# A change to a kernel

A Trainium2 kernel in Tile for eight cores. Each change is traced through the code before it is run; then its result is given, and at the end why.

## The inputs

From the reference program:

~~~python
kernel_name = 'mk_conv_preact_d2_conv_nchw384_25aa02'
def setup_float32(seed: int = 0):
    np.random.seed(seed)
    _w = jnp.asarray
    def _rec_inputs():
        import jax
        import jax.numpy as jnp
        _gk = jax.random.key(0)
        x = -0.0001538 + 1 * jax.random.normal(jax.random.fold_in(_gk, 1), (4, 384, 64, 64), jnp.float32)
        return x
    x = _rec_inputs()
    def _L0_conv_setup():
        import jax, jax.numpy as jnp
        import numpy as np
        DIM = 384
        D_STATE = 16
        D_CONV = 4
        EXPAND = 2
        D_INNER = EXPAND * DIM
        DT_RANK = DIM // 16
        B_SZ, H_SP, W_SP = (4, 64, 64)
        def _silu(v):
            return v * jax.nn.sigmoid(v)
        key = jax.random.key(0)
        ks = jax.random.split(key, 12)
        s = lambda k, shape, scale: jax.random.normal(k, shape, dtype=jnp.float32) * scale
        x = jax.random.normal(ks[0], (B_SZ, DIM, H_SP, W_SP), dtype=jnp.float32)
        inputs = {'x': x, 'ln_w': jnp.ones((DIM,), jnp.float32), 'ln_b': jnp.zeros((DIM,), jnp.float32), 'in_proj_w': s(ks[1], (2 * D_INNER, DIM), DIM ** (-0.5)), 'conv_w': s(ks[2], (D_INNER, 1, D_CONV), D_CONV ** (-0.5)), 'conv_b': s(ks[3], (D_INNER,), 0.02), 'x_proj_w': s(ks[4], (DT_RANK + 2 * D_STATE, D_INNER), D_INNER ** (-0.5)), 'dt_w': s(ks[5], (D_INNER, DT_RANK), DT_RANK ** (-0.5)), 'dt_b': s(ks[6], (D_INNER,), 0.5) - 4.0, 'A_log': jnp.log(jnp.broadcast_to(jnp.arange(1, D_STATE + 1, dtype=jnp.float32), (D_INNER, D_STATE))), 'D': jnp.ones((D_INNER,), jnp.float32), 'out_proj_w': s(ks[7], (DIM, D_INNER), D_INNER ** (-0.5))}
        return inputs
    _L0_conv_all = _L0_conv_setup()
    _L0_conv_in = {k: v for k, v in _L0_conv_all.items() if k in ('ln_w', 'ln_b', 'in_proj_w', 'conv_w', 'conv_b', 'x_proj_w', 'dt_w', 'dt_b', 'A_log', 'D', 'out_proj_w', )}
    del _L0_conv_all
    def _L1_conv_setup():
        import jax, jax.numpy as jnp
        import numpy as np
        K, P, S, HEADS = (3, 1, 2, 12)
        key = jax.random.key(0)
        ks = jax.random.split(key, 6)
        B, C, H, W = (8, 384, 64, 64)
        k4h = K ** 4 * HEADS
        return {'x': jax.random.normal(ks[0], (B, C, H, W), jnp.float32), 'attn_w': jax.random.normal(ks[1], (k4h, C), jnp.float32) * 0.02, 'attn_b': jnp.zeros((k4h,), jnp.float32), 'conv_w': jax.random.normal(ks[2], (K * K * C, C), jnp.float32) * np.sqrt(2.0 / (K * K * C)), 'proj_w': jax.random.normal(ks[3], (C, C), jnp.float32) * 0.02, 'proj_b': jnp.zeros((C,), jnp.float32)}
    _L1_conv_all = _L1_conv_setup()
    _L1_conv_in = {k: v for k, v in _L1_conv_all.items() if k in ('attn_w', 'attn_b', 'conv_w', 'proj_w', 'proj_b', )}
    del _L1_conv_all
    return {
        "x": x,
        "L0_conv_ln_w": _L0_conv_in["ln_w"],
        "L0_conv_ln_b": _L0_conv_in["ln_b"],
        "L0_conv_in_proj_w": _L0_conv_in["in_proj_w"],
        "L0_conv_conv_w": _L0_conv_in["conv_w"],
        "L0_conv_conv_b": _L0_conv_in["conv_b"],
        "L0_conv_x_proj_w": _L0_conv_in["x_proj_w"],
        "L0_conv_dt_w": _L0_conv_in["dt_w"],
        "L0_conv_dt_b": _L0_conv_in["dt_b"],
        "L0_conv_A_log": _L0_conv_in["A_log"],
        "L0_conv_D": _L0_conv_in["D"],
        "L0_conv_out_proj_w": _L0_conv_in["out_proj_w"],
        "L1_conv_attn_w": _L1_conv_in["attn_w"],
        "L1_conv_attn_b": _L1_conv_in["attn_b"],
        "L1_conv_conv_w": _L1_conv_in["conv_w"],
        "L1_conv_proj_w": _L1_conv_in["proj_w"],
        "L1_conv_proj_b": _L1_conv_in["proj_b"],
    }
def setup_inputs():
    return {k: jnp.asarray(v).astype(jnp.bfloat16) for k, v in setup_float32(0).items()}
~~~

## The kernel

This version passes the check below. Parts that the changes do not touch are left out, as marked.

~~~python
import numpy as np
import concourse.bass as bass
from concourse import mybir
from concourse.replica_groups import get_cc_xor_peer_info
BF = mybir.dt.bfloat16
F32 = mybir.dt.float32
ALU = mybir.AluOpType
ACT = mybir.ActivationFunctionType
AX = mybir.AxisListType
ET = mybir.EngineType
T = 512
NCH = 8
NS = 16
HEADS = 12
PAIRS = [[0, 1], [2, 3], [4, 5], [6, 7]]
def input_shard_spec():
    return {
        "x": (("core_a", "core_b"), None, None, None),
        "L0_conv_dt_w": ("hbm", None),
        "L0_conv_dt_b": ("hbm",),
        "L0_conv_A_log": ("hbm", None),
        "L0_conv_D": ("hbm",),
        "L0_conv_out_proj_w": (None, "hbm"),
    }
def _bf16(a):
    import ml_dtypes
    return np.asarray(a, dtype=np.float32).astype(ml_dtypes.bfloat16)
def kernel(tc, ins, outs):
# ... lines 29 to 31 left out
    V, S, G, PE = nc.vector, nc.scalar, nc.gpsimd, nc.tensor
# ... lines 33 to 43 left out
    R_d = [nc.dram_tensor(f"red{k}", [128, 8, 3 * T], BF, kind="Internal") for k in range(NCH)]
    D_d = [nc.dram_tensor(f"bdiag{h}", [128, 4, 128, 8], BF, kind="Internal") for h in range(2)]
    X_d = [nc.dram_tensor(f"xdbl{k}", [56, 8, T], BF, kind="Internal") for k in range(NCH)]
    C_d = [nc.dram_tensor(f"cst{k}", [NS, T], BF, kind="Internal") for k in range(NCH)]
    attnT_d = nc.dram_tensor("attnT_d", [128, 3, 972], BF, kind="Internal")
    convT_d = nc.dram_tensor("convT_d", [9, 128, 3, 384], BF, kind="Internal")
    projT_d = nc.dram_tensor("projT_d", [128, 3, 384], BF, kind="Internal")
# ... lines 51 to 54 left out
    v_d = nc.dram_tensor("v_d", [544, 9, 384], BF, kind="Internal")
    at_d = nc.dram_tensor("at_d", [544, 9, 108], BF, kind="Internal")
    X1_d = nc.dram_tensor("x1pad", [384, 68 * 64], BF, kind="Internal")
    with tc.sbuf_pool(name="keep", bufs=1) as keep:
        ident = keep.tile([128, 128], BF, name="ident")
        ones_row = keep.tile([1, 128], BF, name="ones_row")
        V.memset(ones_row[:], 1.0)
        onesm = keep.tile([128, 128], BF, name="onesm")
        V.memset(onesm[:], 1.0)
        onesf = keep.tile([128, 128], F32, name="onesf")
        V.memset(onesf[:], 1.0)
        gmask = keep.tile([128, 3, 384], BF, name="gmask")
        flags = keep.tile([128, 4], F32, name="flags")
        st2 = keep.tile([128, 3, NCH, 6], F32, name="st2")
        hbuf = keep.tile([128, 48, 512], BF, name="hbuf")
        hflat = hbuf[:].rearrange("p a f -> p (a f)")
        convT = hflat[:, 0:10368].rearrange("p (t k o) -> p t k o", t=3, k=9)
        attnT = hflat[:, 10752:13668].rearrange("p (t o) -> p t o", t=3)
        projT = hflat[:, 13668:14820].rearrange("p (t o) -> p t o", t=3)
        xf = hflat[:, 14848:21568].rearrange("p (t r w) -> p t r w", t=3, r=35)
        attnb = keep.tile([1, 972], BF, name="attnb")
        projb32 = keep.tile([128, 3], F32, name="projb32")
        imask = keep.tile([128, 14], F32, name="imask")
        mv2 = keep.tile([128, 3, 2], F32, name="mv2")
        e2 = keep.tile([128, 3, 2, 1], F32, name="e2")
        s2 = keep.tile([128, 3], F32, name="s2")
        b2 = keep.tile([128, 3], F32, name="b2")
        def gn_sums(pool, psum, e, nq, tag):
            es = pool.tile([128, 3, 2, 3, nq], BF, name=f"es_{tag}")
            er = pool.tile([128, 3, 2, nq], F32, name=f"er_{tag}")
# ... lines 85 to 88 left out
            gp = psum.tile([128, 512], F32, name="m")
# ... lines 90 to 96 left out
        def gn_coeffs(pool, gp, nq, inv, s, b, tag):
            g = pool.tile([128, 3, 2], F32, name=f"g_{tag}")
            V.tensor_reduce(g[:], gp[:, 0:18 * nq].rearrange("p (c a b) -> p c a b", c=3, a=2), axis=AX.X, op=ALU.add)
            V.tensor_scalar(g[:], g[:], inv, None, ALU.mult)
            var = pool.tile([128, 3], F32, name=f"var_{tag}")
            V.tensor_tensor(var[:], g[:, :, 0], g[:, :, 0], ALU.mult)
            V.tensor_tensor(var[:], g[:, :, 1], var[:], ALU.subtract)
            V.tensor_scalar(var[:], var[:], 0.0, 1e-5, ALU.max, ALU.add)
            S.activation(var[:], var[:], ACT.Sqrt)
            V.reciprocal(s, var[:])
            V.scalar_tensor_tensor(b, g[:, :, 0], -1.0, s, ALU.mult, ALU.mult)
        with tc.sbuf_pool(name="mw", bufs=1) as mw, tc.sbuf_pool(name="ma", bufs=2) as ma, \
                tc.psum_pool(name="psm", bufs=2) as psm:
            inT = mw.tile([128, 3, 768], BF, name="inT")
            wb = mw.tile([128, 6], F32, name="wb")
            xpT = mw.tile([128, 3, 56], BF, name="xpT")
            dtT = mw.tile([24, 384], BF, name="dtT")
            outT = mw.tile([128, 3, 384], BF, name="outT")
            cdiag = mw.tile([128, 3, 4, 128], BF, name="cdiag")
            convb = mw.tile([128, 3], F32, name="convb")
            dtb = mw.tile([128, 3], F32, name="dtb")
            aneg = mw.tile([128, 3, NS], F32, name="aneg")
            anegT = mw.tile([128, NS, 3], F32, name="anegT")
            ddiag = mw.tile([128, 3, 128], BF, name="ddiag")
            fident = mw.tile([128, 128], BF, name="fident")
            sb1 = mw.tile([128, 6], F32, name="sb1")
            rstd = mw.tile([128, 32], BF, name="rstd")
            coef = mw.tile([128, 3, 3, 2], BF, name="coef")
            bsum = mw.tile([128, 2], F32, name="bsum")
# ... lines 126 to 128 left out
            lnsum = mw.tile([128, 2, 32], F32, name="lnsum")
            lnvar = mw.tile([128, 32], F32, name="lnvar")
            def ln_stats(psum, tb0, tb1):
                n = tb1 - tb0
                lp = psum.tile([128, 512], F32, name="m")
# ... lines 134 to 153 left out
            with tc.sbuf_pool(name="pw", bufs=1) as pw, tc.psum_pool(name="pps", bufs=4) as pps:
                wn = pw.tile([128, 6, 384], BF, name="wn")
                xpn = pw.tile([56, 384], BF, name="xpn")
                cwn = pw.tile([128, 3, 4], BF, name="cwn")
                cbn = pw.tile([128, 3], BF, name="cbn")
                lnw = pw.tile([128, 3], BF, name="lnw")
                lnb = pw.tile([128, 3], BF, name="lnb")
                dtn = pw.tile([128, 3, 24], BF, name="dtn")
                dtbn = pw.tile([128, 3], BF, name="dtbn")
                aln = pw.tile([128, 3, NS], BF, name="aln")
                dn = pw.tile([128, 3], BF, name="dn")
                on = pw.tile([128, 3, 384], BF, name="on")
                pieces_ = [(ct, q) for q in range(2) for ct in range(3)]
                def load_x(i):
                    ct, q = pieces_[i]
                    sync.dma_start(out=xall[:, ct, 2048 * q:2048 * q + 2048], in_=xin[ct, :, 2048 * q:2048 * q + 2048])
# ... lines 170 to 174 left out
                W = ins["L0_conv_in_proj_w"]
# ... lines 176 to 192 left out
                st1 = pw.tile([128, 3, 2, 2], F32, name="st1")
                junk = pw.tile([128, 2048], BF, name="junk")
# ... lines 195 to 203 left out
                cf = pw.tile([128, 3, 3], F32, name="cf")
# ... lines 205 to 209 left out
                bb = pw.tile([128, 3, 2], F32, name="bb")
                V.tensor_copy(bb[:, :, 0], sb1[:, 3:6])
                V.tensor_tensor(bb[:, :, 1], sb1[:, 3:6], sb1[:, 3:6], ALU.mult)
                bp_ = pps.tile([128, 512], F32, name="m")
# ... lines 214 to 217 left out
                lnw32 = pw.tile([128, 3], F32, name="lnw32")
                V.tensor_copy(lnw32[:], lnw[:])
                wT = pw.tile([128, 3, 768], BF, name="wT")
                wS = pw.tile([128, 3, 768], BF, name="wS")
                for ct in range(3):
                    tp = pps.tile([128, 1024], BF, name="m")
# ... lines 224 to 227 left out
                wbp = pps.tile([128, 512], F32, name="m")
# ... lines 229 to 233 left out
                for e0 in range(0, 768, 384):
                    cm = pps.tile([128, 512], F32, name="m")
# ... lines 236 to 241 left out
                tp = pps.tile([128, 1024], BF, name="m")
# ... lines 243 to 245 left out
                cw32 = pw.tile([128, 3, 4], F32, name="cw32")
# ... lines 247 to 252 left out
                tp = pps.tile([128, 1024], BF, name="m")
# ... lines 254 to 259 left out
                zd = pw.tile([128, 4096], BF, name="zd")
# ... lines 261 to 266 left out
                d32 = pw.tile([128, 3], F32, name="d32")
# ... lines 268 to 270 left out
                for j in range(3):
                    tp = pps.tile([128, 1024], BF, name="m")
# ... lines 273 to 279 left out
            ):
                LA = 12
                YL = 4
                BUSY = {5, 6, 7, 8, 9, 10, 12, 13, 14, 16, 17, 18, 20, 40, 42}
                SL = 3 * NS
                state = [dict() for _ in range(NCH)]
                xbt = mw.tile([128, 3, T + 4], BF, name="xbt")
                V.memset(xbt[:], 0.0)
                later = []
                def weight_pieces():
                    aw = ins["L1_conv_attn_w"].rearrange("(hp q) c -> q hp c", q=9)
                    for q in range(9):
                        yield aw[q], 108, attnT_d[:, :, 108 * q:108 * q + 108], 0.25
                    for k in range(9):
                        for ot in range(3):
                            r0 = 384 * k + 128 * ot
                            yield ins["L1_conv_conv_w"][r0:r0 + 128, :], 128, convT_d[k, :, :, 128 * ot:128 * ot + 128], 1.0
                    for ot in range(3):
                        yield (ins["L1_conv_proj_w"][128 * ot:128 * ot + 128, :], 128,
                               projT_d[:, :, 128 * ot:128 * ot + 128], 1.0)
                pieces = weight_pieces()
                loaded = []
                def weight_load():
                    nxt = next(pieces, None)
                    if nxt is not None:
                        src, rows, dst, scale = nxt
                        t = ma.tile([128, 384], BF, name="wload")
                        sync.dma_start(out=t[0:rows, :], in_=src)
                        loaded.append((t, rows, dst, scale))
                def weight_piece():
                    if loaded:
                        t, rows, dst, scale = loaded.pop(0)
                        tp = psm.tile([128, 1024], BF, name="m")
                        for ct in range(3):
                            PE.transpose(tp[:, 128 * ct:128 * ct + rows], t[0:rows, 128 * ct:128 * ct + 128], ident[0:rows, 0:rows])
                        def evac():
                            w = ma.tile([128, 3, 128], BF, name="wst")
                            S.mul(w[:, :, 0:rows], tp[:, 0:384].rearrange("p (a b) -> p a b", b=128)[:, :, 0:rows], scale)
                            sync.dma_start(out=dst, in_=w[:, :, 0:rows])
                        later.append(evac)
                    weight_load()
                def carry(kc, g0, g1):
                    V.tensor_tensor(state[kc]["cy"][:, g0:g1], state[kc]["a0"][:].rearrange("p n j -> p (n j)")[:, g0:g1],
                                    hbuf[:, g0:g1, T - 1], ALU.mult)
                def load_xo(kc):
                    if kc < NCH:
                        state[kc]["xo"] = ma.tile([128, 3, T], BF, name="xo", bufs=3)
                        sync.dma_start(out=state[kc]["xo"][:], in_=xin[:, :, T * kc:T * kc + T].rearrange("t p f -> p t f"))
                def feed(kc):
                    d = state[kc]
                    items = []
                    def load():
# ... lines 332 to 334 left out
                        d["xr"] = ma.tile([128, 3, T], BF, name="xr", bufs=1)
                        rp = psm.tile([128, 512], F32, name="m")
# ... lines 337 to 340 left out
                        def evac():
                            d["rb"] = ma.tile([128, T], BF, name="rb", bufs=1)
                            S.copy(d["rb"][:], rp[:])
                        later.append(evac)
                    items.append((0, load))
                    def norm():
                        V.tensor_tensor(d["xr"][:], d["xr"][:], d["rb"][:].unsqueeze(1).to_broadcast([128, 3, T]), ALU.mult)
                    def scaled(ct):
                        S.activation(d["xr"][:, ct, :], d["xo"][:, ct, :], ACT.Identity, scale=sb1[:, ct:ct + 1], bias=sb1[:, 3 + ct:4 + ct])
# ... lines 350 to 352 left out
                    def tail():
                        V.tensor_copy(xbt[:, :, 1:4], xbt[:, :, T + 1:T + 4])
                    items.append((5, tail))
                    def inp(i):
                        p = psm.tile([128, 512], F32, name="m")
                        for ct in range(3):
                            PE.matmul(p[:], inT[:, ct, 128 * i:128 * i + 128], d["xr"][:, ct, :], start=(ct == 0), stop=(ct == 2))
                        return p
                    def inproj(i):
                        p = inp(i)
                        later.append(lambda: S.activation(xbt[:, i, 4:T + 4], p[:], ACT.Identity, bias=wb[:, i:i + 1]))
                    for i in range(3):
                        items.append((6 + 2 * i, lambda i=i: inproj(i)))
                    def conv(i):
                        p = psm.tile([128, 512], F32, name="m")
                        for kk in range(4):
                            PE.matmul(p[:], cdiag[:, i, kk, :], xbt[:, i, 1 + kk:1 + kk + T], start=(kk == 0), stop=(kk == 3))
                        def evac():
                            if i == 0:
                                d["xc"] = ma.tile([128, 3, T], BF, name="xc")
                            S.activation(d["xc"][:, i, :], p[:], ACT.Silu, bias=convb[:, i:i + 1])
                        later.append(evac)
# ... lines 375 to 377 left out
                    def gate(j):
                        p = inp(3 + j)
                        def evac():
                            d["sz"][j] = ma.tile([128, T], BF, name=f"sz{j}")
                            S.activation(d["sz"][j][:], p[:], ACT.Silu, bias=wb[:, 3 + j:4 + j])
                        later.append(evac)
                    for j in range(3):
                        items.append(((16, 18, 20)[j], lambda j=j: gate(j)))
                    def xproj():
                        p = psm.tile([128, 512], F32, name="m")
                        for i in range(3):
                            PE.matmul(p[0:56, :], xpT[:, i, :], d["xc"][:, i, :], start=(i == 0), stop=(i == 2))
                        def evac():
                            d["xd"] = ma.tile([56, T], BF, name="xd")
                            S.copy(d["xd"][:], p[0:56, :])
                        later.append(evac)
                    items.append((17, xproj))
                    def xswap():
                        inc = pc.remote_dma_broadcast_einops(
                            X_d[kc][:, :, :], d["xd"][:], remote_sem=pc.sems[NCH + kc], repeat="R p f -> S p R f")
                        pc.wait_inc(pc.sems[NCH + kc], inc, acquire=[X_d[kc][:, :, :]])
                        d["xq"] = ma.tile([56, T], BF, name="xq", bufs=1)
                        sync.dma_start(out=d["xq"][:], in_=X_d[kc][:, bass.ds((pid // 2) * 2 + (1 - hb), 1), :].rearrange("p a f -> p (a f)"))
                    items.append((19, xswap))
                    def xsum():
                        V.tensor_tensor(d["xd"][:], d["xd"][:], d["xq"][:], ALU.add)
                        sync.dma_start(out=C_d[kc][:, :], in_=d["xd"][40:56, :])
                    items.append((29, xsum))
                    def btrans():
                        bp = psm.tile([128, 1024], BF, name="m")
                        for tb in range(4):
                            PE.transpose(bp[:, 64 * tb:64 * tb + 56], d["xd"][:, 128 * tb:128 * tb + 128], ident[0:56, 0:56])
                        def evac():
                            bt = ma.tile([128, 4, NS], BF, name="bt")
                            S.copy(bt[:], bp[:, 0:256].rearrange("p (a b) -> p a b", b=64)[:, :, 24:40])
                            d["cb"], d["D"] = [], []
                            for h in range(2):
# ... lines 415 to 417 left out
                                D = ma.tile([128, 4, 128, 8], BF, name="D", bufs=3)
                                sync.dma_start(out=D[:], in_=v)
                                d["D"].append(D)
                                for c2 in (2 * h, 2 * h + 1):
                                    cb = ma.tile([128, 4, T], BF, name="cb", bufs=5)
# ... lines 423 to 426 left out
                    def delta(j):
                        p = psm.tile([128, 512], F32, name="m")
                        PE.matmul(p[:], dtT[:, 128 * j:128 * j + 128], d["xd"][0:24, :], start=True, stop=True)
                        def evac():
                            if j == 0:
                                d["dt"] = ma.tile([128, 3, T], BF, name="dt")
                            S.activation(d["dt"][:, j, :], p[:], ACT.Softplus, bias=dtb[:, j:j + 1])
                        later.append(evac)
                    for j in range(3):
                        items.append(((32, 33, 36)[j], lambda j=j: delta(j)))
                    def mulu():
                        d["u"] = ma.tile([128, 3, T], BF, name="u", bufs=1)
                        V.tensor_tensor(d["u"][:], d["dt"][:], d["xc"][:], ALU.mult)
                    items.append((38, mulu))
                    def decay():
                        d["a0"] = ma.tile([128, NS, 3], F32, name="a0")
                        V.tensor_tensor(d["a0"][:], anegT[:], d["dt"][:, :, 0].unsqueeze(1).to_broadcast([128, NS, 3]), ALU.mult)
                        later.append(lambda: S.activation(d["a0"][:], d["a0"][:], ACT.Exp))
                        d["cy"] = ma.tile([128, 48], BF, name="cy")
# ... lines 446 to 448 left out
                    def utrans(tb):
                        if tb == 0:
                            d["uT"] = ma.tile([128, 4, 384], BF, name="uT")
                        tp = psm.tile([128, 1024], BF, name="m")
                        for a in range(2):
                            for j in range(3):
                                PE.transpose(tp[:, 384 * a + 128 * j:384 * a + 128 * j + 128],
                                             d["u"][:, j, 128 * (tb + a):128 * (tb + a) + 128], ident[:])
                        later.append(lambda: S.copy(d["uT"][:, tb:tb + 2, :].rearrange("p a b -> p (a b)"), tp[:, 0:768]))
# ... lines 458 to 467 left out
                def finish(k):
# ... lines 469 to 471 left out
                    def gated(j):
                        d["yg"][j] = ms.tile([128, T], BF, name=f"yg{j}")
                        V.tensor_tensor(d["yg"][j][:], d["y"][j][:], d["sz"][j][:], ALU.mult)
                    for j in range(3):
                        items.append((j + 2, lambda j=j: gated(j)))
                    def outproj(ct):
                        if ct == 0:
                            d["po"] = ms.tile([128, 3, T], BF, name="po")
                        p = psm.tile([128, 512], F32, name="m")
                        for j in range(3):
                            PE.matmul(p[:], outT[:, j, 128 * ct:128 * ct + 128], d["yg"][j][:], start=(j == 0), stop=False)
                        PE.matmul(p[:], fident[:], d["xo"][:, ct, :], start=False, stop=True)
                        later.append(lambda: S.copy(d["po"][:, ct, :], p[:]))
# ... lines 485 to 487 left out
                    def exchange():
                        inc = pc.remote_dma_broadcast_einops(
                            R_d[k][:, :, :], d["po"][:].rearrange("p t f -> p (t f)"),
                            remote_sem=pc.sems[k], repeat="R p f -> S p R f")
                        pc.wait_inc(pc.sems[k], inc, acquire=[R_d[k][:, :, :]])
                        d["xs"] = ms.tile([128, 3, T], BF, name="xs")
                        sync.dma_start(out=d["xs"][:], in_=R_d[k][:, bass.ds((pid // 2) * 2 + (1 - hb), 1), :].rearrange("p a (t f) -> p (a t) f", t=3))
                    items.append((11, exchange))
                    def combine(ct):
                        G.tensor_tensor(d["xs"][:, ct, :], d["xs"][:, ct, :], d["po"][:, ct, :], ALU.add)
                        if ct == 2:
                            sync.dma_start(out=X1_d.rearrange("(t p) f -> p t f", p=128)[:, :, 64 + T * k:64 + T * k + T],
                                           in_=d["xs"][:])
                    for ct in range(3):
                        items.append((26 + 2 * ct, lambda ct=ct: combine(ct)))
                    def stats(ct):
                        V.bn_stats(st2[:, ct, k, :], d["xs"][:, ct, :])
# ... lines 505 to 507 left out
                NG = SL * NCH
                at_, bt_, hct = {}, {}, {}
                def loc(g):
                    s = g % SL
                    return state[g // SL], g // SL, s // 3, s % 3
                def emit_exp(g):
                    d, k, n, j = loc(g)
                    a = ms.tile([128, T], F32, name="a", bufs=LA + 1)
                    S.activation(a[:], d["dt"][:, j, :], ACT.Exp, scale=aneg[:, j, n:n + 1])
                    at_[g] = a
                def emit_b(g):
                    if g >= NG:
                        return
                    d, k, n, j = loc(g)
                    bp = psb.tile([128, 512], F32, name="b")
                    tbs = (0, 1, 2, 3) if g % SL - 2 in BUSY else (0, 0, 1, 2, 3)
                    for i, tb in enumerate(tbs):
                        PE.matmul(bp[:, 128 * tb:128 * tb + 128], d["uT"][:, tb, 128 * j:128 * j + 128],
                                  d["D"][n // 8][:, tb, :, n % 8], start=True, stop=(k == 0 or i != len(tbs) - 4))
                        if k and i == len(tbs) - 4:
                            PE.matmul(bp[:, 0:1], ident[:], d["cy"][:, 3 * n + j:3 * n + j + 1], start=False, stop=True)
                    bt_[g] = bp
                def emit_scan(g):
                    d, k, n, j = loc(g)
                    h = hs[j][n]
                    V.tensor_tensor_scan(h, at_.pop(g)[:], bt_.pop(g)[:], 0.0, ALU.mult, ALU.add)
                    hc = ms.tile([128, T], BF, name="hc", bufs=6)
                    (V if g in (NG - 1, NG - 3, NG - 5) else G).tensor_tensor(hc[:], h, d["cb"][n // 4][:, n % 4, :], ALU.mult)
                    hct[g] = hc
                def emit_y(g):
                    if g < 0:
                        return
                    d, k, n, j = loc(g)
                    if n == 0:
                        d.setdefault("y", [None] * 3)[j] = psy.tile([128, 512], F32, name=f"y{j}")
                        PE.matmul(d["y"][j][:], ddiag[:, j, :], d["xc"][:, j, :], start=True, stop=False)
                    PE.matmul(d["y"][j][:], ident[:], hct.pop(g)[:], start=False, stop=(n == NS - 1))
                def flush():
                    todo = list(later)
                    later.clear()
                    for f in todo:
                        f()
                pr7 = ms.tile([128, 3, T], BF, name="pr7")
                def preload(s):
# ... lines 552 to 555 left out
                    if s == 35:
                        sync.dma_start(out=attnT, in_=attnT_d[:, :, :])
                        sync.dma_start(out=projT, in_=projT_d[:, :, :])
                        ab = ma.tile([128, 4, 384], BF, name="uT")
                        abf = ab[0:1].rearrange("p a b -> p (a b)")
                        sync.dma_start(out=abf[:, 0:972], in_=ins["L1_conv_attn_b"].rearrange("(o f) -> o f", o=1))
                        pb = ma.tile([128, NS, 3], BF, name="pb", bufs=1)
# ... lines 563 to 565 left out
                        state[7]["xe"] = ma.tile([128, 3, T], BF, name="xr", bufs=1)
# ... lines 567 to 577 left out
                def last_outproj():
                    d = state[NCH - 1]
                    d["po"] = ms.tile([128, 3, T], BF, name="po")
                    ps = [psm.tile([128, 512], F32, name="m") for _ in range(2)]
# ... lines 582 to 586 left out
                    for j in range(3):
                        emit_y(NG - 3 + j)
                        yg.append(ms.tile([128, T], BF, name=f"yg{j}"))
                        V.tensor_tensor(yg[j][:], d["y"][j][:], d["sz"][j][:], ALU.mult)
                        if j == 1:
                            ps.append(psb.tile([128, 512], F32, name="b"))
# ... lines 593 to 599 left out
                    dummy = ms.tile([128, 1], F32, name="dummy")
# ... lines 601 to 672 left out
        with (
            tc.sbuf_pool(name="la", bufs=1) as la, tc.sbuf_pool(name="lw", bufs=2) as lwk,
        ):
            xk = [la.tile([128, 3, 35 * 32], BF, name=f"xk{kj}") for kj in range(3)]
            xkr = [t_[:].rearrange("p t (r w) -> p t r w", w=32) for t_ in xk]
            o_all = la.tile([128, 3, 9, 544], BF, name="o_all")
            pooled = la.tile([128, 3, 17, 32], BF, name="pooled")
            G.memset(xkr[0][:, :, :, 0], 0.0)
            for part, (spans, a0, a1) in enumerate(((((0, 0, 5), (1, 0, 4)), 0, 4), (((0, 5, 18), (1, 4, 17)), 4, 17))):
                for ct in range(3):
                    for pr, q0, q1 in spans:
                        src = xf[:, ct, 2 * q0 + pr:2 * q1 + pr - 1:2, :]
                        o = 18 * pr
                        V.tensor_scalar(xkr[1][:, ct, o + q0:o + q1, :], src[:, :, 0:63:2], s2[:, ct:ct + 1], b2[:, ct:ct + 1],
                                        ALU.mult, ALU.add)
                        S.activation(xkr[2][:, ct, o + q0:o + q1, :], src[:, :, 1:64:2], ACT.Identity,
                                     scale=s2[:, ct:ct + 1], bias=b2[:, ct:ct + 1])
                if part == 0:
                    for kj in (1, 2):
                        V.tensor_scalar(xkr[kj][:, :, 0, :], xkr[kj][:, :, 0, :], flags[:, 1:2], None, ALU.mult)
                for pr, q0, q1 in spans:
                    o = 18 * pr
                    (G if part else V).tensor_copy(xkr[0][:, :, o + q0:o + q1, 1:32], xkr[2][:, :, o + q0:o + q1, 0:31])
                w0, w1 = 32 * a0, 32 * a1
                tt = lwk.tile([128, 14, 5, 108], BF, name="bd", bufs=1)[:].rearrange("p a b c -> p (a b c)")
                t1, t2 = (tt[:, 1248 * i:1248 * i + 1248].rearrange("p (t f) -> p t f", t=3) for i in range(2))
                V.tensor_tensor(t1[:, :, 0:w1 - w0], xk[1][:, :, 576 + w0:576 + w1], xk[1][:, :, 32 + w0:32 + w1], ALU.add)
                V.tensor_tensor(t2[:, :, 0:w1 - w0], xk[2][:, :, 576 + w0:576 + w1], xk[2][:, :, 32 + w0:32 + w1], ALU.add)
                V.tensor_tensor(pooled[:, :, a0:a1, :].rearrange("p t r w -> p t (r w)"), t1[:, :, 0:w1 - w0], t2[:, :, 0:w1 - w0], ALU.add)
            pf = pooled[:].rearrange("p t r w -> p t (r w)")
            with (
                tc.psum_pool(name="psl", bufs=1) as psl,
                tc.psum_pool(name="psv", bufs=2) as psv,
                tc.psum_pool(name="pso", bufs=2) as pso,
                tc.psum_pool(name="psq", bufs=2) as psq,
            ):
                scale = float(32 ** -0.5)
                def vconv(tl):
                    r0, nr = 4 * tl, (4 if tl < 4 else 1)
                    m = 32 * nr
                    vt = lwk.tile([128, 9, 384], BF, name="vt", bufs=1)
                    for q in range(9):
                        ki, kj = q // 3, q % 3
                        p = psv.tile([128, 512], F32, name="v")
                        for ct in range(3):
                            o_ = 32 * (18 * (ki % 2) + r0 + ki // 2)
                            PE.matmul(p[0:m, 0:384], xk[kj][:, ct, o_:o_ + m],
                                      convT[:, ct, q, :], start=(ct == 0), stop=(ct == 2))
                        if q % 2:
                            V.tensor_copy(vt[0:m, q, :], p[0:m, 0:384])
                        else:
                            S.copy(vt[0:m, q, :], p[0:m, 0:384])
                    sync.dma_start(out=v_d[128 * tl:128 * tl + m], in_=vt[0:m])
                def attn(tl):
                    p0 = 128 * tl
                    m = min(128, 544 - p0)
                    lg = psl.tile([128, 1024], F32, name="lg")
                    for a, b in ((0, 512), (512, 972)):
                        for ct in range(3):
                            PE.matmul(lg[0:m, a:b], pf[:, ct, p0:p0 + m], attnT[:, ct, a:b], start=(ct == 0), stop=False)
                        PE.matmul(lg[0:m, a:b], ones_row[:, 0:m], attnb[:, a:b], start=False, stop=True)
                    mx = lwk.tile([128, 108], F32, name="mx")
                    V.tensor_reduce(mx[0:m, :], lg[0:m, 0:972].rearrange("p (q h) -> p h q", q=9), axis=AX.X, op=ALU.max)
                    sb = lwk.tile([128, 9, 108], F32, name="sb", bufs=1)
                    V.tensor_tensor(sb[0:m], lg[0:m, 0:972].rearrange("p (q h) -> p q h", q=9),
                                    mx[0:m, :].unsqueeze(1).to_broadcast([m, 9, 108]), ALU.subtract)
                    ex = lwk.tile([128, 9, 108], BF, name="ex", bufs=1)
                    S.activation(ex[0:m], sb[0:m], ACT.Exp, scale=scale)
                    sm = lwk.tile([128, 108], F32, name="sm")
                    V.tensor_reduce(sm[0:m, :], ex[0:m].rearrange("p q h -> p h q"), axis=AX.X, op=ALU.add)
                    rc = lwk.tile([128, 108], F32, name="rc")
                    V.reciprocal(rc[0:m, :], sm[0:m, :])
                    if tl == 4:
                        V.tensor_scalar(rc[0:m, :], rc[0:m, :], flags[0:m, 2:3], None, ALU.mult)
                    rcb = lwk.tile([128, 108], BF, name="rcb")
                    V.tensor_copy(rcb[0:m, :], rc[0:m, :])
                    at = lwk.tile([128, 9, 108], BF, name="at")
                    V.tensor_tensor(at[0:m], ex[0:m], rcb[0:m, :].unsqueeze(1).to_broadcast([m, 9, 108]), ALU.mult)
                    S.dma_start(out=at_d[p0:p0 + m], in_=at[0:m])
                def regroup(tl):
                    vg = lwk.tile([128, 9, 384], BF, name="vg")
                    ag = lwk.tile([128, 9, 108], BF, name="ag")
                    q0 = 126 * tl
                    if tl == 4:
                        V.memset(ag[:, 2, :], 0.0)
                    for dst, src, eng in ((ag, at_d, S), (vg, v_d, sync)):
                        ng, rem = (9, 0) if tl < 4 else (2, 12)
                        eng.dma_start(out=dst[0:126, 0:ng, :],
                                      in_=src[q0:q0 + 14 * ng].rearrange("(g i) q f -> (i q) g f", i=14))
                        if rem:
                            eng.dma_start(out=dst[0:9 * rem, ng, :],
                                          in_=src[q0 + 14 * ng:q0 + 14 * ng + rem].rearrange("i q f -> (i q) f"))
                    return vg, ag
                def mix(tl, vg, ag):
                    ng = 9 if tl < 4 else 3
                    for g0_, g1_ in ((0, 5), (5, 9)):
                        g1_ = min(g1_, ng)
                        if g1_ <= g0_:
                            continue
                        w = g1_ - g0_
                        bd = lwk.tile([128, 14, 5, 108], BF, name="bd", bufs=1)
                        for i in range(14):
                            if i % 4 == 3:
                                S.activation(bd[0:126, i, 0:w, :], ag[0:126, g0_:g1_, :], ACT.Copy, scale=imask[0:126, i:i + 1])
                            else:
                                V.tensor_scalar(bd[0:126, i, 0:w, :], ag[0:126, g0_:g1_, :], imask[0:126, i:i + 1], None, ALU.mult)
                        for gg in range(g0_, g1_):
                            g0 = 126 * tl + 14 * gg
                            np_ = min(14, 544 - g0)
                            op = pso.tile([128, 3, 128], F32, name="o")
                            for h in range(HEADS):
                                hr = 32 * (h % 4)
                                PE.matmul(op[hr:hr + 32, h // 4, 0:9 * np_], vg[0:9 * np_, gg, 32 * h:32 * h + 32],
                                          bd[0:9 * np_, 0:np_, gg - g0_, 9 * h:9 * h + 9], start=True, stop=True,
                                          tile_position=(0, hr), skip_group_check=True)
                            src = op[:, :, 0:9 * np_].rearrange("c t (i p) -> c t p i", p=9)
                            S.copy(o_all[:, :, :, g0:g0 + np_], src)
                def project(rb):
                    gat = lwk.tile([128, 8, 1536], BF, name="gat")
                    fin = gat[:, 0, :].rearrange("p (t f) -> p t f", t=3)
                    m0 = 4 * rb
                    for ot in range(3):
                        p = psq.tile([128, 8, 64], F32, name="q")
                        mms = []
                        for ki in (1, 2, 0):
                            for kj in (1, 2, 0):
                                for ct in range(3):
                                    ms_ = m0 + (1 if ki == 0 else 0)
                                    rhs = o_all[:, ct, 3 * ki + kj, 32 * ms_:32 * ms_ + 128].rearrange("p (r w) -> p r w", w=32)
                                    ra = 0 if ki == 1 else 1
                                    if kj == 1:
                                        dst = p[:, ra:8:2, 0:64:2]
                                    elif kj == 2:
                                        dst = p[:, ra:8:2, 1:64:2]
                                    else:
                                        rhs = rhs[:, :, 1:32]
                                        dst = p[:, ra:8:2, 1:62:2]
                                    mms.append((dst, projT[:, ct, 128 * ot:128 * ot + 128], rhs))
                        for n_, (o_, l_, r_) in enumerate(mms):
                            PE.matmul(o_, l_, r_, start=(n_ == 0), stop=(n_ == len(mms) - 1), skip_group_check=True)
                        V.scalar_tensor_tensor(fin[:, ot, :], p[:].rearrange("p r w -> p (r w)"), projb32[:, ot:ot + 1],
                                               xf[:, ot, 1 + 8 * rb:9 + 8 * rb, :].rearrange("p r w -> p (r w)"),
                                               ALU.add, ALU.add)
                    with tc.collective(replica_groups=[list(range(8))], shared_outs=[gat[:, 1:8, :]], sems=2) as cc:
                        passed = cc.remote_sem_update_broadcast(cc.sems[1]).ins
                        for arm in tc.SwitchCoreId([ET.Pool], n=128):
                            r = arm.logical % 8
                            if r:
                                peer = get_cc_xor_peer_info(arm.logical, r)
                                cc.remote_dma(gat[:, r, :], gat[:, 0, :], remote_sem=cc.sems[0],
                                              pid=peer.peer_pid, routing_id=peer.peer_routing_id,
                                              dma_engine_mask=peer.peer_dma_mask)
                                continue
                            total = sum(bin(get_cc_xor_peer_info(arm.logical + q, q).peer_dma_mask).count("1") for q in range(1, 8))
                            cc.wait_inc(cc.sems[0], total, acquire=[gat[:, 1:8, :]])
                            for b in range(4):
                                src = gat[:, 2 * b:2 * b + 2, :].rearrange("p a (t f) -> p a t f", t=3)
                                for t_ in range(3):
                                    dst = out[b, 128 * t_:128 * t_ + 128].rearrange("p (a h) w -> p a (h w)", a=2)
                                    G.dma_start(out=dst[:, :, 512 * rb:512 * rb + 512], in_=src[:, :, t_, :])
                        cc.wait_inc(cc.sems[1], passed.remote_sem_inc(), acquire=[gat[:, 1:8, :]])
                attn(0)
                vconv(0)
                pend = regroup(0)
                for tl in range(5):
                    if tl < 4:
                        attn(tl + 1)
                        vconv(tl + 1)
                    nxt = regroup(tl + 1) if tl < 4 else None
                    mix(tl, *pend)
                    pend = nxt
                    if tl >= 1:
                        project(tl - 1)
~~~

## The check

Each version is built for the chip and then run in the instruction-level simulator with its race detector on. The run must end, and the outputs must be finite and agree with the reference within bounds. A version can fail by a data race, a semaphore race, a deadlock, NaN or inf, wrong values, a read of memory that it has not written, or a refusal by the build. The simulator fills memory that was never written with NaN and refuses most reads of bytes that still belong to an earlier tile. Tile gives a tile its slot at its first write; tiles of one tag take their slots in the order in which the code first writes them, while other ready work may be reordered; a deadlock over slots is found when the kernel is built.

## Change 1, to the kernel above

~~~diff
--- before.py
+++ after.py
@@ -678,7 +678,8 @@
             o_all = la.tile([128, 3, 9, 544], BF, name="o_all")
             pooled = la.tile([128, 3, 17, 32], BF, name="pooled")
             G.memset(xkr[0][:, :, :, 0], 0.0)
-            for part, (spans, a0, a1) in enumerate(((((0, 0, 5), (1, 0, 4)), 0, 4), (((0, 5, 18), (1, 4, 17)), 4, 17))):
+            def frame(part):
+                spans, a0, a1 = ((((0, 0, 5), (1, 0, 4)), 0, 4), (((0, 5, 18), (1, 4, 17)), 4, 17))[part]
                 for ct in range(3):
                     for pr, q0, q1 in spans:
                         src = xf[:, ct, 2 * q0 + pr:2 * q1 + pr - 1:2, :]
@@ -710,19 +711,19 @@
                 def vconv(tl):
                     r0, nr = 4 * tl, (4 if tl < 4 else 1)
                     m = 32 * nr
-                    vt = lwk.tile([128, 9, 384], BF, name="vt", bufs=1)
-                    for q in range(9):
-                        ki, kj = q // 3, q % 3
-                        p = psv.tile([128, 512], F32, name="v")
-                        for ct in range(3):
+                    for ki in range(3):
+                        vt = lwk.tile([128, 3, 384], BF, name="vt", bufs=4)
+                        for kj in range(3):
+                            p = psv.tile([128, 512], F32, name="v")
                             o_ = 32 * (18 * (ki % 2) + r0 + ki // 2)
-                            PE.matmul(p[0:m, 0:384], xk[kj][:, ct, o_:o_ + m],
-                                      convT[:, ct, q, :], start=(ct == 0), stop=(ct == 2))
-                        if q % 2:
-                            V.tensor_copy(vt[0:m, q, :], p[0:m, 0:384])
-                        else:
-                            S.copy(vt[0:m, q, :], p[0:m, 0:384])
-                    sync.dma_start(out=v_d[128 * tl:128 * tl + m], in_=vt[0:m])
+                            for ct in range(3):
+                                PE.matmul(p[0:m, 0:384], xk[kj][:, ct, o_:o_ + m], convT[:, ct, 3 * ki + kj, :],
+                                          start=(ct == 0), stop=(ct == 2))
+                            if kj == 1:
+                                V.tensor_copy(vt[0:m, kj, :], p[0:m, 0:384])
+                            else:
+                                S.copy(vt[0:m, kj, :], p[0:m, 0:384])
+                        sync.dma_start(out=v_d[128 * tl:128 * tl + m, 3 * ki:3 * ki + 3], in_=vt[0:m])
                 def attn(tl):
                     p0 = 128 * tl
                     m = min(128, 544 - p0)
@@ -772,7 +773,9 @@
                         w = g1_ - g0_
                         bd = lwk.tile([128, 14, 5, 108], BF, name="bd", bufs=1)
                         for i in range(14):
-                            if i % 4 == 3:
+                            if i % 4 == 2:
+                                G.tensor_scalar(bd[0:126, i, 0:w, :], ag[0:126, g0_:g1_, :], imask[0:126, i:i + 1], None, ALU.mult)
+                            elif i % 4 == 3:
                                 S.activation(bd[0:126, i, 0:w, :], ag[0:126, g0_:g1_, :], ACT.Copy, scale=imask[0:126, i:i + 1])
                             else:
                                 V.tensor_scalar(bd[0:126, i, 0:w, :], ag[0:126, g0_:g1_, :], imask[0:126, i:i + 1], None, ALU.mult)
@@ -791,31 +794,39 @@
                     gat = lwk.tile([128, 8, 1536], BF, name="gat")
                     fin = gat[:, 0, :].rearrange("p (t f) -> p t f", t=3)
                     m0 = 4 * rb
-                    for ot in range(3):
-                        p = psq.tile([128, 8, 64], F32, name="q")
-                        mms = []
-                        for ki in (1, 2, 0):
+                    passes = ([(1, 0, 4), (2, 0, 4), (0, 0, 4)],) if rb < 3 else                         ([(1, 0, 3), (2, 0, 3)], [(1, 3, 1), (2, 3, 1), (0, 0, 4)])
+                    ps = [None] * 3
+                    def part(ot, ks):
+                        if ps[ot] is None:
+                            ps[ot] = (psq.tile([128, 8, 64], F32, name="q") if rb < 3 or ot < 2 else
+                                      psv.tile([128, 512], F32, name="v")[:].rearrange("p (r w) -> p r w", w=64))
+                        p = ps[ot]
+                        for ki, y0, ny in ks:
                             for kj in (1, 2, 0):
                                 for ct in range(3):
-                                    ms_ = m0 + (1 if ki == 0 else 0)
-                                    rhs = o_all[:, ct, 3 * ki + kj, 32 * ms_:32 * ms_ + 128].rearrange("p (r w) -> p r w", w=32)
-                                    ra = 0 if ki == 1 else 1
+                                    ms_ = m0 + y0 + (1 if ki == 0 else 0)
+                                    rhs = o_all[:, ct, 3 * ki + kj, 32 * ms_:32 * ms_ + 32 * ny].rearrange("p (r w) -> p r w", w=32)
+                                    ra = 2 * y0 + (0 if ki == 1 else 1)
+                                    rz = 2 * (y0 + ny)
                                     if kj == 1:
-                                        dst = p[:, ra:8:2, 0:64:2]
+                                        dst = p[:, ra:rz:2, 0:64:2]
                                     elif kj == 2:
-                                        dst = p[:, ra:8:2, 1:64:2]
+                                        dst = p[:, ra:rz:2, 1:64:2]
                                     else:
                                         rhs = rhs[:, :, 1:32]
-                                        dst = p[:, ra:8:2, 1:62:2]
-                                    mms.append((dst, projT[:, ct, 128 * ot:128 * ot + 128], rhs))
-                        for n_, (o_, l_, r_) in enumerate(mms):
-                            PE.matmul(o_, l_, r_, start=(n_ == 0), stop=(n_ == len(mms) - 1), skip_group_check=True)
-                        V.scalar_tensor_tensor(fin[:, ot, :], p[:].rearrange("p r w -> p (r w)"), projb32[:, ot:ot + 1],
-                                               xf[:, ot, 1 + 8 * rb:9 + 8 * rb, :].rearrange("p r w -> p (r w)"),
-                                               ALU.add, ALU.add)
+                                        dst = p[:, ra:rz:2, 1:62:2]
+                                    PE.matmul(dst, projT[:, ct, 128 * ot:128 * ot + 128], rhs,
+                                              start=((ki, y0, kj, ct) == (1, 0, 1, 0)), stop=((ki, kj, ct) == (0, 0, 2)),
+                                              skip_group_check=True)
+                        if ks[-1][0] == 0:
+                            V.scalar_tensor_tensor(fin[:, ot, :], p[:, :, :].rearrange("p r w -> p (r w)"), projb32[:, ot:ot + 1],
+                                                   xf[:, ot, 1 + 8 * rb:9 + 8 * rb, :].rearrange("p r w -> p (r w)"),
+                                                   ALU.add, ALU.add)
+                    return gat, [lambda ks=ks: [part(ot, ks) for ot in range(3)] for ks in passes]
+                def gather(rb, gat):
                     with tc.collective(replica_groups=[list(range(8))], shared_outs=[gat[:, 1:8, :]], sems=2) as cc:
                         passed = cc.remote_sem_update_broadcast(cc.sems[1]).ins
-                        for arm in tc.SwitchCoreId([ET.Pool], n=128):
+                        for arm in tc.SwitchCoreId([ET.Pool, ET.SP], n=128):
                             r = arm.logical % 8
                             if r:
                                 peer = get_cc_xor_peer_info(arm.logical, r)
@@ -829,17 +840,30 @@
                                 src = gat[:, 2 * b:2 * b + 2, :].rearrange("p a (t f) -> p a t f", t=3)
                                 for t_ in range(3):
                                     dst = out[b, 128 * t_:128 * t_ + 128].rearrange("p (a h) w -> p a (h w)", a=2)
-                                    G.dma_start(out=dst[:, :, 512 * rb:512 * rb + 512], in_=src[:, :, t_, :])
+                                    sync.dma_start(out=dst[:, :, 512 * rb:512 * rb + 512], in_=src[:, :, t_, :])
                         cc.wait_inc(cc.sems[1], passed.remote_sem_inc(), acquire=[gat[:, 1:8, :]])
+                frame(0)
                 attn(0)
                 vconv(0)
+                frame(1)
                 pend = regroup(0)
+                gats = []
                 for tl in range(5):
                     if tl < 4:
                         attn(tl + 1)
                         vconv(tl + 1)
                     nxt = regroup(tl + 1) if tl < 4 else None
+                    if tl == 4:
+                        gat, runs = project(3)
+                        gats.append(gat)
+                        runs[0]()
                     mix(tl, *pend)
                     pend = nxt
-                    if tl >= 1:
-                        project(tl - 1)
+                    if tl >= 2:
+                        gather(tl - 2, gats[tl - 2])
+                    if 1 <= tl < 4:
+                        gat, runs = project(tl - 1)
+                        gats.append(gat)
+                        runs[0]()
+                runs[1]()
+                gather(3, gats[3])
~~~

### Trace

1. The diff, hunk by hunk.
- The loop over `part` becomes `frame(part)`. It touches `xk`, `pooled` and tag "bd", and frame(1) moves after `vconv(0)`.
- `vconv` stores per `ki`: tag "vt" goes from one [128,9,384] slot to four [128,3,384] slots, with three DMAs to `v_d`.
- `mix` puts i = 2, 6, 10 on `G.tensor_scalar`.
- `project` is split into passes over `p`, with `ot == 2` of rb 3 in tag "v". The collective becomes `gather`, with SP added to the switch and the out DMAs on `sync`.
- The driver delays each gather and starts rb 3 before `mix(4)`.

2. Do `attn(0)` and `vconv(0)` read rows that frame(0) has not made?
- `attn(0)` reads `pf` 0:128, pooled rows 0 to 3, and a0, a1 = 0, 4 writes these.
- The pooled sum reads `xk` rows 18 to 21 and 1 to 4.
- `vconv(0)` reads from 32*(18*(ki%2)+ki//2): rows 0-3, 18-21 and 1-4.
- Spans (0,0,5) and (1,0,4) write rows 0-4 and 18-21. Column 0 of `xkr[0]` comes from `G.memset`, and columns 1:32 from the copy in the same frame.
- The flag multiply on row 0 precedes that copy. Every row is covered.

3. frame(1) writes rows 5-17 and 22-34, disjoint from those. `vconv(1)` has r0 = 4 and reads rows 4-7, 22-25 and 5-8. frame(1) is emitted before it. `vconv(4)`, m = 32, reads rows 16, 34 and 17, the last being 17 < 18. Tag "bd" is first written by frame(0), frame(1), then `mix(0)`. Each earlier user ends without needing a later one, so one slot suffices.

4. Does "vt" still fit? The growth is 4*2304 - 6912 = 2304 bytes. The sum, each tile rounded up to 32 bytes:
- keep: 256+256+256+512+2304+32+576+49152+1952+32+64+32*4 = 55520.
- la: 3*6720+29376+3264 = 52800.
- lw: vt 9216, mx 896, sb 3904, ex 1952, sm 896, rc 896, rcb 448, at 3904, vg 13824, ag 3904, bd 15136, gat 49152; total 104128.
- All: 212448. The Trainium skill's SBUF page leaves about 208 KiB. About 400 bytes remain on the printed tiles. It is tight, but inside.

5. Do the three stores cover `v_d`? `3 * ki:3 * ki + 3` covers q 0-8, and q = 3*ki+kj matches `convT[:, ct, 3 * ki + kj, :]`. `regroup(tl)` reads rows 126*tl to 126*tl+126, at most 128*(tl+1), so `vconv` 0 to tl supply them. At tl = 4 it reads 504 to 544, which `vconv(3)` and `vconv(4)` supply. Tile orders the DRAM write and read. `vt` is filled for 0:m and read for 0:m.

6. Is the GpSimd operand legal? `bd`, `ag` and `imask` are all SBUF; PSUM, which the Trainium skill's PSUM page forbids to GpSimd, is not involved. Slices i of `bd` are disjoint, and the matmuls depend on all of them. The values are the same masked product.

7. `project` for rb < 3. Passes are (1,0,4), (2,0,4), (0,0,4); ra = 0,1,1 and rz = 8 reproduce the old destinations. Start occurs once, at (1,0,1,0); stop at ki = 0, kj = 0, ct = 2, the last one. Each `ot` is evacuated before the next, so psq's two slots rotate.

8. `project(3)`, first pass: does it read `o_all` too early? m0 = 12, y0 = 0, ny = 3 reads columns 384 to 480. `mix(3)` wrote 378 to 504. Second pass: y0 = 3 reads 480 to 512 and ki = 0 reads 32*13 = 416 to 544, both after `mix(4)`, which writes 504 to 544. Destination rows: first 0,2,4 and 1,3,5; then 6, 7, and 1,3,5,7 for ki = 0. Each output row thus receives the same contributions as before.

9. Does the long open accumulation lose sums? In the first pass `start` is true only for (1,0,1,0). In the second, y0 = 3 or ki = 0 never matches, so no second clear occurs. The PSUM page says an unflagged matmul overwrites where the bit is clear and adds where it is set. Rows 6 and 7 are clear until first touched. The three open groups sit in two psq banks and one psv bank. `mix(4)` uses pso, and `vconv(4)` already ran at tl = 3, so nothing else claims psv. The bank count stays 2+2+2+2 = 8. No slot cycle follows.

10. The `gat` slots. First writes are the `fin` writes: project(0) at tl 1, (1) at tl 2, (2) at tl 3, (3) in `runs[1]`. `gat` 2 takes the slot of `gat` 0, whose gather is emitted at tl 2; `gat` 3 takes that of `gat` 1, gathered at tl 3. `gather(2)` at tl 4 precedes `runs[1]`. Although `project(3)` calls `tile()` early, its first pass never writes `gat`. No gather waits behind its slot's successor.

11. The out DMAs on `sync`. `cc.wait_inc(cc.sems[0], total, acquire=[gat[:, 1:8, :]])` precedes them, so Tile makes SP depend on the acquired bytes; `gat[:, 0]` comes from VectorE through `fin`. SP now issues inside the switch, and ET.SP is listed. Shapes are [128,2,512] on both sides. HWDGE cannot cast; `out` is made in left-out lines, while inputs are bf16, so a cast is not indicated. The slot is released only after these reads, as Tile tracks them.

12. Can the cores block one another? The receiver (r = 0) waits for seven senders in gather k. A sender needs its own `fin` and the receiver's earlier signals. The `passed` update is issued before the switch, so no sender's final wait depends on the receiver's data wait. The receiver's SP and Pool hold back only its own later work, including the GpSimd mask slices of the next `mix`. Every core runs gathers 0,1,2,3 in order, and `total` is unchanged. The semaphore count closes.

13. No fault was found. The riskiest new access is the first pass of `project(3)` before `mix(4)`; `rhs = o_all[..., 32 * ms_:32 * ms_ + 32 * ny]` with ny = 3 stops at 480, below the 504 that `mix(3)` reached. Residual doubts are the roughly 400 spare bytes and SP inside the switch. The forecast is a pass.

Verdict before the run: it passes the check (chance of passing: 80 in 100).

### Result

The version passed the check.

## Why change 1 passed

A near version read memory that it had not written, or went out of bounds:

~~~text
concourse.bass_interp.WorkerFailure: Worker process crashed during simulation: 1 (exit code 1), 2 (exit code 1), 3 (exit code 1), 4 (exit code 1), 5 (exit code 1), 6 (exit code 1), 7 (exit code 1), 8 (exit code 1)
Worker 1 raised RuntimeError: Attempt to read data for sbuf tensor o_all_7372 (id: 1128) accessed memory that's potentially conflicting with
- xr_7031 (line 566, id: 1103)
(The other workers' errors are in this exception's `raised`, and on stderr.)
~~~

From that version to this one:

~~~diff
--- before.py
+++ after.py
@@ -795,5 +795,5 @@
                     fin = gat[:, 0, :].rearrange("p (t f) -> p t f", t=3)
                     m0 = 4 * rb
-                    kis = ((1, 2, 0),) if rb < 3 else ((1, 2), (0,))
+                    passes = ([(1, 0, 4), (2, 0, 4), (0, 0, 4)],) if rb < 3 else                         ([(1, 0, 3), (2, 0, 3)], [(1, 3, 1), (2, 3, 1), (0, 0, 4)])
                     ps = [None] * 3
                     def part(ot, ks):
@@ -802,25 +802,26 @@
                                       psv.tile([128, 512], F32, name="v")[:].rearrange("p (r w) -> p r w", w=64))
                         p = ps[ot]
-                        for ki in ks:
+                        for ki, y0, ny in ks:
                             for kj in (1, 2, 0):
                                 for ct in range(3):
-                                    ms_ = m0 + (1 if ki == 0 else 0)
-                                    rhs = o_all[:, ct, 3 * ki + kj, 32 * ms_:32 * ms_ + 128].rearrange("p (r w) -> p r w", w=32)
-                                    ra = 0 if ki == 1 else 1
+                                    ms_ = m0 + y0 + (1 if ki == 0 else 0)
+                                    rhs = o_all[:, ct, 3 * ki + kj, 32 * ms_:32 * ms_ + 32 * ny].rearrange("p (r w) -> p r w", w=32)
+                                    ra = 2 * y0 + (0 if ki == 1 else 1)
+                                    rz = 2 * (y0 + ny)
                                     if kj == 1:
-                                        dst = p[:, ra:8:2, 0:64:2]
+                                        dst = p[:, ra:rz:2, 0:64:2]
                                     elif kj == 2:
-                                        dst = p[:, ra:8:2, 1:64:2]
+                                        dst = p[:, ra:rz:2, 1:64:2]
                                     else:
                                         rhs = rhs[:, :, 1:32]
-                                        dst = p[:, ra:8:2, 1:62:2]
+                                        dst = p[:, ra:rz:2, 1:62:2]
                                     PE.matmul(dst, projT[:, ct, 128 * ot:128 * ot + 128], rhs,
-                                              start=((ki, kj, ct) == (1, 1, 0)), stop=((ki, kj, ct) == (0, 0, 2)),
+                                              start=((ki, y0, kj, ct) == (1, 0, 1, 0)), stop=((ki, kj, ct) == (0, 0, 2)),
                                               skip_group_check=True)
-                        if ks[-1] == 0:
+                        if ks[-1][0] == 0:
                             V.scalar_tensor_tensor(fin[:, ot, :], p[:, :, :].rearrange("p r w -> p (r w)"), projb32[:, ot:ot + 1],
                                                    xf[:, ot, 1 + 8 * rb:9 + 8 * rb, :].rearrange("p r w -> p (r w)"),
                                                    ALU.add, ALU.add)
-                    return gat, [lambda ks=ks: [part(ot, ks) for ot in range(3)] for ks in kis]
+                    return gat, [lambda ks=ks: [part(ot, ks) for ot in range(3)] for ks in passes]
                 def gather(rb, gat):
                     with tc.collective(replica_groups=[list(range(8))], shared_outs=[gat[:, 1:8, :]], sems=2) as cc:
~~~

The riskiest place is `runs[0]()` at tl 4, which reads `o_all` before `mix(4)` is emitted. By then `mix(0)` to `mix(3)` have written columns 0 to 503: `mix(3)` starts at 126*3 = 378 and adds 9 groups of 14. The first pass is `[(1, 0, 3), (2, 0, 3)]`, so ms_ = 12 and `32 * ms_:32 * ms_ + 32 * ny` is 384:480. The unwritten 504 to 543 are left to `runs[1]()`, after `mix(4)`; there (1, 3, 1) and (2, 3, 1) read 480:512, and (0, 0, 4) reads 416:544.

The near version's first pass took ki 1 and 2 with `+ 128`, that is 384:512. Columns 504 to 511 had no writer before that read. The message says a read of `o_all` touched memory potentially conflicting with `xr_7031`, which by its line fits `state[7]["xe"] = ma.tile(..., name="xr", bufs=1)`, an earlier pool's tile. The reading instruction is not named, but only the matmuls of `project` read `o_all`, and of these only the first pass of `project(3)` reached columns not yet written; the differing lines remove exactly that reach.

The rule comes from the check and the message: a read emitted before any write of its bytes finds another tile's data or memory that was never written. In the original kernel `project(3)` stood after `mix(4)`, which protected the full 128 columns. A chip run of the near version is not run; it would probably multiply stale columns.

The trace in hindsight. Step 8 decided it, and its ranges recount: 384 to 480 against 504 written, then 480 to 512 and 416 to 544 after `mix(4)`. Step 13 named this same access.

Step 12 is too quick as to Pool in "The receiver's SP and Pool hold back": `cc.wait_inc` here only declares a count and itself holds no engine. The acquired `gat` reads in the arm are now `sync.dma_start`, so SP's reads wait, and no Pool read of `gat[:, 1:8]` remains there. Its "the receiver's earlier signals" was a guess.

Step 11's cast remark rested on left-out lines for `out`; the build accepted the DMAs. Step 4's sum recounts to 212448, and the pass settles the space doubt and SP in the switch for the tool, not for the chip.

To carry over. When part of a consumer is moved ahead of the last producer call, compare the exact column range each early read covers with the last column already written, since a tile's size or a rounded-up block can reach past it.
